# Division of the causal diagonal masking between GpSimd and VectorE in the first (global) attention layer

A Trainium2 kernel in raw Bass, reviewed for correctness before it was run.

## The reference

~~~python
import numpy as np
import jax
import jax.numpy as jnp
def _softmax(x, axis=-1):
    return jax.nn.softmax(x, axis=axis)
def _gelu(x):
    return jax.nn.gelu(x, approximate=True)
def _silu(x):
    return jax.nn.silu(x)
def _sigmoid(x):
    return jax.nn.sigmoid(x)
def _layernorm(x, axis=-1, eps=1e-05):
    m = jnp.mean(x, axis=axis, keepdims=True)
    v = jnp.var(x, axis=axis, keepdims=True)
    return (x - m) / jnp.sqrt(v + eps)
def _scatter_add(tgt, idx, src, axis=0):
    return tgt.at[idx].add(src)
def _segment_sum(src, seg, n):
    return jax.ops.segment_sum(src, seg, n)
kernel_name = 'mk_seq_postln_d1_jaxref_r8_4b2c8f'
def setup_inputs(seed: int=0):
    np.random.seed(seed)
    _w = jnp.asarray
    def _L0_attn_setup():
        import jax, jax.numpy as jnp
        import numpy as np
        D = 128
        H = 16
        KVH = 4
        HD = D // H
        LAT = 32
        WIN = 32
        B, S = (1, 256)
        BASE_G, BASE_L = (1000000.0, 10000.0)
        EPS = 1e-06
        def rmsnorm(x, w):
            return x * jax.lax.rsqrt(jnp.mean(x * x, axis=-1, keepdims=True) + EPS) * w
        def qk_norm(x):
            return x * jax.lax.rsqrt(jnp.mean(x * x, axis=-1, keepdims=True) + EPS)
        def rope(x, base):
            s, hd = (x.shape[-2], x.shape[-1])
            inv_freq = 1.0 / base ** (jnp.arange(0, hd, 2, dtype=jnp.float32) / hd)
            freqs = jnp.arange(s, dtype=jnp.float32)[:, None] * inv_freq[None, :]
            cos, sin = (jnp.cos(freqs), jnp.sin(freqs))
            xe, xo = (x[..., ::2], x[..., 1::2])
            out = jnp.stack([xe * cos - xo * sin, xe * sin + xo * cos], axis=-1)
            return out.reshape(x.shape)
        def split_heads(x, n_heads):
            b, s, _ = x.shape
            return x.reshape(b, s, n_heads, HD).transpose(0, 2, 1, 3)
        def repeat_kv(x):
            return jnp.repeat(x, H // KVH, axis=1)
        def sdpa(q, k, v, mask):
            scores = jnp.einsum('bhqd,bhkd->bhqk', q, k) / np.sqrt(HD).astype(np.float32)
            scores = jnp.where(mask, scores, jnp.float32(-1e+30))
            probs = jax.nn.softmax(scores, axis=-1)
            return jnp.einsum('bhqk,bhkd->bhqd', probs, v)
        def merge_heads(x):
            b, h, s, hd = x.shape
            return x.transpose(0, 2, 1, 3).reshape(b, s, h * hd)
        def global_latent_attn(x, wq, w_kv_down, w_k_up, w_v_up, wo):
            q = split_heads(x @ wq, H)
            latent = x @ w_kv_down
            k = split_heads(latent @ w_k_up, KVH)
            v = split_heads(latent @ w_v_up, KVH)
            q, k = (rope(q, BASE_G), rope(k, BASE_G))
            q, k = (qk_norm(q), qk_norm(k))
            k, v = (repeat_kv(k), repeat_kv(v))
            i = jnp.arange(x.shape[1])
            causal = i[:, None] >= i[None, :]
            return merge_heads(sdpa(q, k, v, causal)) @ wo
        def local_gqa_attn(x, wq, wk, wv, wo):
            q = split_heads(x @ wq, H)
            k = split_heads(x @ wk, KVH)
            v = split_heads(x @ wv, KVH)
            q, k = (rope(q, BASE_L), rope(k, BASE_L))
            q, k = (qk_norm(q), qk_norm(k))
            k, v = (repeat_kv(k), repeat_kv(v))
            i = jnp.arange(x.shape[1])
            diff = i[:, None] - i[None, :]
            mask = (diff >= 0) & (diff < WIN)
            return merge_heads(sdpa(q, k, v, mask)) @ wo
        key = jax.random.key(seed)
        ks = jax.random.split(key, 12)
        std = 0.02
        return {'hidden': jax.random.normal(ks[0], (B, S, D), dtype=jnp.float32), 'norm1_w': jnp.ones((D,), jnp.float32), 'norm2_w': jnp.ones((D,), jnp.float32), 'g_wq': jax.random.normal(ks[1], (D, H * HD), jnp.float32) * std, 'g_kv_down': jax.random.normal(ks[2], (D, LAT), jnp.float32) * std, 'g_k_up': jax.random.normal(ks[3], (LAT, KVH * HD), jnp.float32) * std, 'g_v_up': jax.random.normal(ks[4], (LAT, KVH * HD), jnp.float32) * std, 'g_wo': jax.random.normal(ks[5], (D, D), jnp.float32) * std, 'l_wq': jax.random.normal(ks[6], (D, H * HD), jnp.float32) * std, 'l_wk': jax.random.normal(ks[7], (D, KVH * HD), jnp.float32) * std, 'l_wv': jax.random.normal(ks[8], (D, KVH * HD), jnp.float32) * std, 'l_wo': jax.random.normal(ks[9], (D, D), jnp.float32) * std}
    _L0_attn_in = _L0_attn_setup()
    def _L0_ffn_setup():
        import jax, jax.numpy as jnp
        import numpy as np
        H = 128
        I = 256
        E = 8
        TOP_K = 2
        NUM_SHARED = 1
        key = jax.random.key(seed)
        ks = jax.random.split(key, 9)
        s = 0.02
        x = jax.random.normal(ks[0], (2, 256, H), dtype=jnp.float32)
        sg_w = jax.random.normal(ks[1], (I, H), dtype=jnp.float32) * s
        su_w = jax.random.normal(ks[2], (I, H), dtype=jnp.float32) * s
        sd_w = jax.random.normal(ks[3], (H, I), dtype=jnp.float32) * s
        router_w = jax.random.normal(ks[4], (E, H), dtype=jnp.float32) * s
        routing_bias = jnp.zeros((E,), dtype=jnp.float32)
        wg = jax.random.normal(ks[5], (E, I, H), dtype=jnp.float32) * s
        wu = jax.random.normal(ks[6], (E, I, H), dtype=jnp.float32) * s
        wd = jax.random.normal(ks[7], (E, H, I), dtype=jnp.float32) * s
        return {'x': x, 'sg_w': sg_w, 'su_w': su_w, 'sd_w': sd_w, 'router_w': router_w, 'routing_bias': routing_bias, 'wg': wg, 'wu': wu, 'wd': wd}
    _L0_ffn_in = _L0_ffn_setup()
    _d = {'L0_attn_hidden': _L0_attn_in['hidden'], 'L0_attn_norm1_w': _L0_attn_in['norm1_w'], 'L0_attn_norm2_w': _L0_attn_in['norm2_w'], 'L0_attn_g_wq': _L0_attn_in['g_wq'], 'L0_attn_g_kv_down': _L0_attn_in['g_kv_down'], 'L0_attn_g_k_up': _L0_attn_in['g_k_up'], 'L0_attn_g_v_up': _L0_attn_in['g_v_up'], 'L0_attn_g_wo': _L0_attn_in['g_wo'], 'L0_attn_l_wq': _L0_attn_in['l_wq'], 'L0_attn_l_wk': _L0_attn_in['l_wk'], 'L0_attn_l_wv': _L0_attn_in['l_wv'], 'L0_attn_l_wo': _L0_attn_in['l_wo'], 'L0_ffn_sg_w': _L0_ffn_in['sg_w'], 'L0_ffn_su_w': _L0_ffn_in['su_w'], 'L0_ffn_sd_w': _L0_ffn_in['sd_w'], 'L0_ffn_router_w': _L0_ffn_in['router_w'], 'L0_ffn_routing_bias': _L0_ffn_in['routing_bias'], 'L0_ffn_wg': _L0_ffn_in['wg'], 'L0_ffn_wu': _L0_ffn_in['wu'], 'L0_ffn_wd': _L0_ffn_in['wd']}
    _x0 = _d['L0_attn_hidden']
    _d['L0_attn_hidden'] = jax.random.normal(jax.random.fold_in(jax.random.key(seed), 1), (4, 1024, 128), dtype=_x0.dtype)
    del _x0
    return _d
def reference(L0_attn_hidden, L0_attn_norm1_w, L0_attn_norm2_w, L0_attn_g_wq, L0_attn_g_kv_down, L0_attn_g_k_up, L0_attn_g_v_up, L0_attn_g_wo, L0_attn_l_wq, L0_attn_l_wk, L0_attn_l_wv, L0_attn_l_wo, L0_ffn_sg_w, L0_ffn_su_w, L0_ffn_sd_w, L0_ffn_router_w, L0_ffn_routing_bias, L0_ffn_wg, L0_ffn_wu, L0_ffn_wd):
    def _L0_attn_ref(hidden, norm1_w, norm2_w, g_wq, g_kv_down, g_k_up, g_v_up, g_wo, l_wq, l_wk, l_wv, l_wo):
        import jax, jax.numpy as jnp
        import numpy as np
        D = 128
        H = 16
        KVH = 4
        HD = D // H
        LAT = 32
        WIN = 32
        B, S = (1, 256)
        BASE_G, BASE_L = (1000000.0, 10000.0)
        EPS = 1e-06
        def rmsnorm(x, w):
            return x * jax.lax.rsqrt(jnp.mean(x * x, axis=-1, keepdims=True) + EPS) * w
        def qk_norm(x):
            return x * jax.lax.rsqrt(jnp.mean(x * x, axis=-1, keepdims=True) + EPS)
        def rope(x, base):
            s, hd = (x.shape[-2], x.shape[-1])
            inv_freq = 1.0 / base ** (jnp.arange(0, hd, 2, dtype=jnp.float32) / hd)
            freqs = jnp.arange(s, dtype=jnp.float32)[:, None] * inv_freq[None, :]
            cos, sin = (jnp.cos(freqs), jnp.sin(freqs))
            xe, xo = (x[..., ::2], x[..., 1::2])
            out = jnp.stack([xe * cos - xo * sin, xe * sin + xo * cos], axis=-1)
            return out.reshape(x.shape)
        def split_heads(x, n_heads):
            b, s, _ = x.shape
            return x.reshape(b, s, n_heads, HD).transpose(0, 2, 1, 3)
        def repeat_kv(x):
            return jnp.repeat(x, H // KVH, axis=1)
        def sdpa(q, k, v, mask):
            scores = jnp.einsum('bhqd,bhkd->bhqk', q, k) / np.sqrt(HD).astype(np.float32)
            scores = jnp.where(mask, scores, jnp.float32(-1e+30))
            probs = jax.nn.softmax(scores, axis=-1)
            return jnp.einsum('bhqk,bhkd->bhqd', probs, v)
        def merge_heads(x):
            b, h, s, hd = x.shape
            return x.transpose(0, 2, 1, 3).reshape(b, s, h * hd)
        def global_latent_attn(x, wq, w_kv_down, w_k_up, w_v_up, wo):
            q = split_heads(x @ wq, H)
            latent = x @ w_kv_down
            k = split_heads(latent @ w_k_up, KVH)
            v = split_heads(latent @ w_v_up, KVH)
            q, k = (rope(q, BASE_G), rope(k, BASE_G))
            q, k = (qk_norm(q), qk_norm(k))
            k, v = (repeat_kv(k), repeat_kv(v))
            i = jnp.arange(x.shape[1])
            causal = i[:, None] >= i[None, :]
            return merge_heads(sdpa(q, k, v, causal)) @ wo
        def local_gqa_attn(x, wq, wk, wv, wo):
            q = split_heads(x @ wq, H)
            k = split_heads(x @ wk, KVH)
            v = split_heads(x @ wv, KVH)
            q, k = (rope(q, BASE_L), rope(k, BASE_L))
            q, k = (qk_norm(q), qk_norm(k))
            k, v = (repeat_kv(k), repeat_kv(v))
            i = jnp.arange(x.shape[1])
            diff = i[:, None] - i[None, :]
            mask = (diff >= 0) & (diff < WIN)
            return merge_heads(sdpa(q, k, v, mask)) @ wo
        x = hidden
        x = x + global_latent_attn(rmsnorm(x, norm1_w), g_wq, g_kv_down, g_k_up, g_v_up, g_wo)
        x = x + local_gqa_attn(rmsnorm(x, norm2_w), l_wq, l_wk, l_wv, l_wo)
        return x
    def _L0_ffn_ref(x, sg_w, su_w, sd_w, router_w, routing_bias, wg, wu, wd):
        import jax, jax.numpy as jnp
        import numpy as np
        H = 128
        I = 256
        E = 8
        TOP_K = 2
        NUM_SHARED = 1
        orig_shape = x.shape
        xt = x.reshape(-1, H)
        T = xt.shape[0]
        shared = jax.nn.silu(xt @ sg_w.T) * (xt @ su_w.T) @ sd_w.T
        shared = shared / NUM_SHARED
        logits = xt @ router_w.T + routing_bias
        probs = jax.nn.sigmoid(logits)
        topk_p, topk_idx = jax.lax.top_k(probs, TOP_K)
        topk_p = topk_p / jnp.sum(topk_p, axis=-1, keepdims=True)
        w = jnp.zeros((T, E), dtype=xt.dtype)
        w = w.at[jnp.arange(T)[:, None], topk_idx].add(topk_p)
        g = jnp.einsum('th,eih->tei', xt, wg)
        u = jnp.einsum('th,eih->tei', xt, wu)
        h = jax.nn.silu(g) * u
        y = jnp.einsum('tei,ehi->teh', h, wd)
        routed = jnp.einsum('te,teh->th', w, y)
        return (shared + routed).reshape(orig_shape)
    x = L0_attn_hidden
    x = _layernorm(x + _L0_attn_ref(x, L0_attn_norm1_w, L0_attn_norm2_w, L0_attn_g_wq, L0_attn_g_kv_down, L0_attn_g_k_up, L0_attn_g_v_up, L0_attn_g_wo, L0_attn_l_wq, L0_attn_l_wk, L0_attn_l_wv, L0_attn_l_wo), axis=-1)
    x = _layernorm(x + _L0_ffn_ref(x, L0_ffn_sg_w, L0_ffn_su_w, L0_ffn_sd_w, L0_ffn_router_w, L0_ffn_routing_bias, L0_ffn_wg, L0_ffn_wu, L0_ffn_wd), axis=-1)
    return x
_drawn_inputs = setup_inputs
def setup_inputs(seed=0):
    import zlib
    import numpy as np
    out = dict(_drawn_inputs(seed))
    spreads = {'L0_attn_norm1_w': (1.0, 0.6),
     'L0_attn_norm2_w': (1.0, 0.6),
     'L0_ffn_routing_bias': (0.0, 0.8)}
    factors = {'L0_attn_g_wq': 8.0,
     'L0_attn_g_kv_down': 8.0,
     'L0_attn_g_k_up': 8.0,
     'L0_attn_g_v_up': 8.0,
     'L0_attn_g_wo': 8.0,
     'L0_attn_l_wq': 8.0,
     'L0_attn_l_wk': 8.0,
     'L0_attn_l_wv': 7.999,
     'L0_attn_l_wo': 8.0,
     'L0_ffn_sg_w': 6.704,
     'L0_ffn_su_w': 6.511,
     'L0_ffn_sd_w': 6.453,
     'L0_ffn_router_w': 8.0,
     'L0_ffn_wg': 8.0,
     'L0_ffn_wu': 8.0,
     'L0_ffn_wd': 8.0}
    for name, (base, spread) in spreads.items():
        noise = np.random.default_rng([zlib.crc32(name.encode()), seed]).standard_normal(out[name].shape)
        drawn = base * np.exp(spread * noise) if base else spread * noise
        out[name] = jnp.asarray(drawn.astype(out[name].dtype))
    for name, factor in factors.items():
        out[name] = (out[name] * factor).astype(out[name].dtype)
    return out
~~~

## The kernel before

This version passed the check below.

Parts that the change does not touch are left out, as marked.

~~~python
from contextlib import ExitStack
import concourse.bass as bass
from concourse import mybir
F32 = mybir.dt.float32
U32 = mybir.dt.uint32
BF16 = mybir.dt.bfloat16
ALU = mybir.AluOpType
ACT = mybir.ActivationFunctionType
AX = mybir.AxisListType
P = 128
D = 128
HEADS, GROUPS, HD = 16, 4, 8
REP = HEADS // GROUPS
B, S = 4, 1024
TPB = S // P
TILES = B * TPB
WINDOW = 32
CT = 4
CN = CT * P
CHUNKS = TILES // CT
QK = (HEADS + GROUPS) * HD
KV = GROUPS * HD
PROJ = QK + KV
PARTS = 3
ROWS = PARTS * PARTS * HD
KPAD = 96
VW = 32
EXPERTS, FF = 8, 256
UNITS = (1 + EXPERTS) * FF // P
WEIGHTS = 2 * FF + FF // P * D
EXPERT_LOADS = 6
RMS_EPS, LN_EPS = 1e-6, 1e-5
BANK = 512
AHEAD = 2
def count(unit, per, nth):
    return (unit + AHEAD) * per + nth
def pair_count(c, par):
    return (c - par) * 8 + (AHEAD + 1) * 16
def prime(engine, semaphore, per):
    engine.nop().then_inc(semaphore, AHEAD * per)
def nth(steps, name):
    return steps.index(name) + 1
BATCH_CHUNKS = TPB // CT
PREPARE = [(0, "square"), (1, "sum"), (2, "invert"), (3, "refine"), (4, "scale", 0), (6, "scale", 1),
           (5, "turn_tokens", 0), (6, "move_tokens", 0), (7, "turn_tokens", 1), (8, "move_tokens", 1),
           (9, "project", 0, 0), (10, "rotate", 0, 0), (11, "project", 0, 1), (12, "rotate", 0, 1),
           (13, "project", 1, 0), (14, "rotate", 1, 0), (15, "project", 1, 1), (16, "rotate", 1, 1)]
PREPARE += [(13, "add", 0), (14, "square_heads", 0), (15, "sum_heads", 0), (16, "invert_heads", 0),
            (17, "normalise", 0), (18, "part1", 0), (19, "rest", 0), (20, "part23", 0),
            (18, "add", 1), (19, "square_heads", 1), (20, "sum_heads", 1), (21, "invert_heads", 1),
            (22, "normalise", 1), (24, "part1", 1), (25, "rest", 1), (26, "part23", 1),
            (21, "turn_parts", 0, 0), (22, "move_parts", 0, 0), (23, "turn_parts", 0, 1), (24, "move_parts", 0, 1),
            (27, "turn_parts", 1, 0), (28, "move_parts", 1, 0), (29, "turn_parts", 1, 1), (30, "move_parts", 1, 1),
            (24, "store", 0), (30, "store", 1)]
PREPARE_STEPS = 31
RING_SLOTS, RING_BANKS = 3, 2
TILE_SLOTS = (0, 3)
PROB_SLOTS = 6
TILE_PROBS = (0, 3, 5, 8)
PROB_BANKS = PROB_SLOTS * RING_BANKS
PV_LAG = 3
LAYERS = 2
RUNS = LAYERS * B
def slots_of_run(run):
    slots = []
    if run >= B:
        for qt in range(TPB):
            slots.append([("full", run, qt, qt, g, g * BANK) for g in range(3)])
            last = [("full", run, qt, qt, 3, 0)]
            if qt:
                last.append(("corner", run, qt, qt - 1, None, BANK))
            slots.append(last)
        return slots
    for qt in range(TPB):
        for kt in [qt] + list(range(qt)):
            for first in range(0, GROUPS, RING_BANKS):
                slots.append([("full", run, qt, kt, first + k, k * BANK) for k in range(RING_BANKS)])
    return slots
STACK_DMAS = 2 * PARTS * PARTS
def attention_layers(nc, st):
    x, ident, ident_bf, eps, q_dram, k_dram = (
        st[k] for k in ("x", "ident", "ident_bf", "rms_eps", "q_dram", "k_dram"))
    slots, first_slot = [], []
    for run in range(RUNS):
        first_slot.append(len(slots))
        slots += slots_of_run(run)
    first_slot.append(len(slots))
    N = len(slots)
    QTILES = RUNS * TPB
    q_of = lambda it: it[1] * TPB + it[2]
    last_of = {}
    for n, items in enumerate(slots):
        for it in items:
            last_of[q_of(it)] = n
    L1 = first_slot[B]
    assert L1 % RING_SLOTS == 0 and L1 % PROB_SLOTS == 0
    score_bank = [n % RING_SLOTS * RING_BANKS if n < L1 else TILE_SLOTS[(n - L1) % 2] for n in range(N)]
    prob_bank = [n % PROB_SLOTS * RING_BANKS if n < L1 else TILE_PROBS[(n - L1) % 4] for n in range(N)]
    score_ring = [RING_SLOTS if n < L1 else len(TILE_SLOTS) for n in range(N)]
    prob_ring = [PROB_SLOTS if n < L1 else len(TILE_PROBS) for n in range(N)]
    order = [q_of(it) for items in slots for it in items]
    weighed_upto = [sum(len(items) for items in slots[:n + 1]) for n in range(N)]
    tile_weighed = [len(order) - order[::-1].index(q) for q in range(QTILES)]
    run_weighed = [weighed_upto[first_slot[run + 1] - 1] for run in range(RUNS)]
    pool_masks, dve_masks, pool_upto, dve_upto = {}, {}, [], []
    for n, items in enumerate(slots):
        diagonal = [it for it in items if it[0] == "full" and it[2] == it[3]]
        if n >= L1 and (n - L1) % 2:
            pool_masks[n] = items
        elif diagonal:
            dve_masks[n] = diagonal
        pool_upto.append(sum(len(m) for m in pool_masks.values()))
        dve_upto.append(len(dve_masks))
    first_weighed = [min(n for n in range(N) if q_of(slots[n][0]) == q) + 1 + PV_LAG for q in range(QTILES)]
    stages_of_end, added_step = [], []
    for q in range(QTILES):
        pause = 2 if q < B * TPB and 3 <= q % TPB < TPB - 1 else 1
        begin = max(last_of[q] + PV_LAG + pause, added_step[-1] if q else 0)
        stages_of_end.append([begin, begin + pause, begin + 2 * pause])
        added_step.append(begin + 2 * pause)
    assert all(added_step[q] < first_weighed[q + 2] for q in range(QTILES - 2))
    def spare_bank(unit, step):
        if unit == RUNS - 1:
            return 2
        done = sum(added < step for added in added_step)
        limit = first_weighed[done + 1] if done + 1 < QTILES else step + 2
        return (done + 1) % 2 if step + 1 < limit else None
    bank_for = {}
    def plan(unit, begin):
        stages, shift = [], 0
        for when, name, *place in sorted(PREPARE, key=lambda stage: stage[0]):
            if name in ("turn_tokens", "project", "turn_parts"):
                while spare_bank(unit, begin + when + shift) is None:
                    shift += 1
                bank_for[unit, name, *place] = spare_bank(unit, begin + when + shift)
            stages.append((begin + when + shift, name, *place))
        return stages
    plans = [plan(0, -PREPARE_STEPS - 1)]
    for unit in range(1, RUNS):
        plans.append(plan(unit, max(plans[-1][-1][0] + 1, added_step[(unit - B + 1) * TPB - 1] + 1 if unit >= B else 0)))
    beside = {}
    for unit, stages in enumerate(plans):
        for when, *stage in stages:
            beside.setdefault(when, []).append((unit, *stage))
    planned = [stages[-1][0] + 1 for stages in plans]
    STEPS_ALL = range(plans[0][0][0], max(added_step[-1], max(beside)) + 1)
    POST = ["denominators", "heads", "heads_moved", "added"]
    ROPE = ["cosine", "sine_even", "sine_odd", "values"]
    NORM = ["head_sum", "head_mean", "head_square", "head_product", "head_factor", "head_scale", "normed"]
    SUM, SPLITS = 6, 3
    def layer(run):
        return run // B
    with ExitStack() as ctx:
        def sb(name, shape, dt=F32):
            return ctx.enter_context(nc.sbuf_tensor(name, shape, dt))
        def ps(name, shape, dt=F32):
            return ctx.enter_context(nc.psum_tensor(name, shape, dt))
        def sem(name):
            return ctx.enter_context(nc.semaphore(name))
        def two(name, shape, dt=F32):
            return [sb(f"{name}{p}", shape, dt) for p in range(2)]
        qs, ks, va, vc = (st[k] for k in ("qs", "ks", "va", "vc"))
        v_all = sb("v_all", [P, TILES, KV])
        prob = sb("prob", [P, PROB_BANKS * BANK])
        sums = sb("sums", [P, REP, P])
        rden = sb("rden", [P, REP, GROUPS])
        on = sb("on", [P, GROUPS, REP, HD])
        ot = sb("ot", [P, P])
        band, edge, window = sb("band", [P, P]), sb("edge", [P, WINDOW]), sb("window", [P, P])
        ps_s = ps("ps_s", [P, RING_SLOTS * RING_BANKS * BANK])
        ps_v = [ps(f"ps_v{p}", [P, REP, P]) for p in range(2)]
        def scores_at(n, at_col, width):
            first = score_bank[n] * BANK + at_col
            return ps_s[:, first:first + width]
        def probs_at(n, at_col, width):
            first = prob_bank[n] * BANK + at_col
            return prob[:, first:first + width]
        def side(bank):
            return ps_s[:, 5 * BANK:6 * BANK] if bank == 2 else ps_v[bank][:].rearrange("p r n -> p (r n)")
        def side_tokens(unit, c):
            return side(bank_for[unit, "turn_tokens", c])
        def side_projected(unit, c, h):
            return side(bank_for[unit, "project", c, h]).rearrange("p (t d) -> p t d", t=2)
        def side_parts(unit, c, h):
            return side(bank_for[unit, "turn_parts", c, h]).bitcast(BF16).rearrange("p (t i n) -> p t i n", t=2, n=P)
        mean, rstd, spare = (sb(n, [P, TPB]) for n in ("mean", "rstd", "spare"))
        xn, xt = sb("xn", [P, CT, D]), two("xt", [P, CN])
        tcos, tsin, roped = (sb(n, [P, CT * QK]) for n in ("tcos", "tsin", "roped"))
        squares = sb("squares", [P, 2 * CT * QK])
        sqh = [squares[:, c * CT * QK:(c + 1) * CT * QK] for c in range(2)]
        sq = squares[:, 0:TPB * D].rearrange("p (t d) -> p t d", d=D)
        hs, hi, head_spare = (sb(n, [P, CT * QK // HD]) for n in ("hs", "hi", "head_spare"))
        part = [sb(f"part{i}", [P, CT * QK], BF16) for i in range(PARTS)]
        zq, zk = two("zq", [P, PARTS, CN], BF16), sb("zk", [PARTS * KV, CN], BF16)
        masks_made, values, rows_cleared = sem("masks_made"), sem("values"), sem("rows_cleared")
        corners = [sem(f"corners{p}") for p in range(2)]
        stacks = [sem(f"stacks{p}") for p in range(2)]
        stored = [sem(f"stored{p}") for p in range(2)]
        scored, exped, masked, masked_dve, weighed = (
            sem(n) for n in ("scored", "exped", "masked", "masked_dve", "weighed"))
        post, sums_out, sums_turned, heads_turned, y_ready = (
            sem(n) for n in ("post", "sums_out", "sums_turned", "heads_turned", "y_ready"))
        squared, summed, logged, inverted = (sem(n) for n in ("squared", "summed", "logged", "inverted"))
# ... lines 204 to 221 left out
        def tiles_of(unit, c=None):
            first = unit % B * TPB
            return slice(first, first + TPB) if c is None else slice(first + c * CT, first + (c + 1) * CT)
        def at_every_step(attend, stages):
            for step in STEPS_ALL:
# ... lines 227 to 232 left out
        def _(sp):
# ... lines 234 to 237 left out
                sp.dma_start(q_dram[unit, :, :, part_of].rearrange("i r n -> r i n"), zq[c][:]
                             ).then_inc(stored[c], 16)
                sp.dma_start(k_dram[unit, :, part_of], zk[:]).then_inc(stored[c], 16)
            def load_stacks(run):
                par = run % 2
                for s in stored:
                    sp.wait_ge(s, 32 * (run + 1))
                if run >= 2:
                    sp.wait_ge(weighed, run_weighed[run - 2])
                for i in range(PARTS):
                    for j in range(PARTS):
                        rows = slice((i * PARTS + j) * HD, (i * PARTS + j + 1) * HD)
                        sp.dma_start(qs[par][rows, :, :], q_dram[run, i].rearrange("(h d) n -> d h n", d=HD)
                                     ).then_inc(stacks[par], 16)
                        sp.dma_start(ks[par][rows, :, :], k_dram[run, j * KV:(j + 1) * KV].rearrange(
                            "(g d) n -> d g n", d=HD)).then_inc(stacks[par], 16)
            def copy_corners(run):
                sp.wait_ge(values, run + 1)
                for g in range(GROUPS):
                    sp.dma_start(vc[run % 2][g * WINDOW:(g + 1) * WINDOW, :, g, :],
                                 va[run % 2][P - WINDOW:P, :, g, :]).then_inc(corners[run % 2], 16)
            def load_experts():
                for name in ("weights", "w_router", "bias", "rank", "multiples", "numbers"):
                    source = st["expert_ins"][name]
                    sp.dma_start(st[name][:], source if len(source.shape) > 1 else source.partition_broadcast(P)
                                 ).then_inc(st["experts_loaded"], 16)
                clear = st["x_rows"].rearrange("(p n) d -> p (n d)", p=P).rearrange("p (a n) -> p a n", n=D)
                sp.dma_start(clear, st["zeros"][:].unsqueeze(1).to_broadcast([P, clear.shape[1], D])
                             ).then_inc(rows_cleared, 16)
            transfers = [(when, 0, store, (unit, *stage[1:])) for unit, stages in enumerate(plans)
                         for when, *stage in stages if stage[0] == "store"]
            for run in range(RUNS):
                free = max(planned[run], first_slot[run - 1] + PV_LAG if run >= 2 else 0)
                transfers.append((free, 1, load_stacks, (run,)))
                if run >= B:
                    transfers.append((free, 2, copy_corners, (run,)))
            transfers.append((planned[1], 3, load_experts, ()))
            for _, _, transfer, where in sorted(transfers, key=lambda t: t[:2]):
                transfer(*where)
            sp.wait_ge(rows_cleared, 16)
        @block.gpsimd
        def _(pool):
            def scale(unit, c):
                k = chunk_of(unit, c)
                pool.wait_ge(summed, SUM * (unit + 1))
                after(pool, xt_turned, k)
                pool.tensor_tensor(xn[:], x[:, tiles_of(unit, c), :],
                                   rstd[:, c * CT:(c + 1) * CT].unsqueeze(2).to_broadcast([P, CT, D]),
                                   ALU.mult).then_inc(xn_ready, 1)
            def add(unit, c):
                k = chunk_of(unit, c)
                pool.wait_ge(rope, rope_value(k, 1, "sine_odd"))
                after(pool, norm, norm_value(k - 1, "normed"))
                pool.tensor_tensor(roped[:], tcos[:], tsin[:], ALU.add).then_inc(roped_ready, 1)
            def square_heads(unit, c):
                k = chunk_of(unit, c)
                pool.wait_ge(roped_ready, k + 1)
                after(pool, split, SPLITS * (k - 1))
                pool.tensor_tensor(sqh[c], roped[:], roped[:], ALU.mult).then_inc(head_squared, 1)
            def rest(unit, c):
                pool.wait_ge(split, SPLITS * chunk_of(unit, c) + 1)
                pool.tensor_tensor(sqh[c], sqh[c], part[0][:], ALU.subtract).then_inc(rest_ready, 1)
            def copy_values(run):
                par = run % 2
                pool.wait_ge(rope, rope_value(chunk_of(run, 1), 1, "values"))
                if run >= 2:
                    pool.wait_ge(weighed, run_weighed[run - 2])
                if run >= B + 2:
                    pool.wait_ge(corners[par], GROUPS * 16 * ((run - B) // 2))
                pool.tensor_copy(va[par][:, :, :, 0:HD],
                                 v_all[:, tiles_of(run), :].rearrange("p t (g d) -> p t g d", d=HD)
                                 ).then_inc(values, 1)
            for m in (band, window, edge):
                pool.memset(m[:], 1.0).then_inc(masks_made, 1)
            pool.wait_ge(masks_made, 3)
            for m in (band, window):
                pool.affine_select(out=m[:], in_=m[:], compare_op=ALU.is_ge, fill=0.0, base=0,
                                   pattern=[[1, P]], channel_multiplier=-1).then_inc(masks_made, 1)
            pool.wait_ge(masks_made, 5)
            pool.affine_select(out=window[:], in_=window[:], compare_op=ALU.is_ge, fill=0.0, base=WINDOW - 1,
                               pattern=[[-1, P]], channel_multiplier=1).then_inc(masks_made, 1)
            for g in range(GROUPS):
                pool.wait_ge(masks_made, 6 + g)
                rows = edge[g * WINDOW:(g + 1) * WINDOW, :]
                pool.affine_select(out=rows, in_=rows, compare_op=ALU.is_gt, fill=0.0, base=0,
                                   pattern=[[-1, WINDOW]], channel_multiplier=1).then_inc(masks_made, 1)
            pool.wait_ge(masks_made, 6 + GROUPS)
            copy_step = {max(planned[run], first_slot[run - 1] + PV_LAG if run >= 2 else 0): run
                         for run in range(RUNS)}
            def attend(step):
                if step - 1 in pool_masks:
                    n = step - 1
                    pool.wait_ge(exped, n + 1)
                    for it in pool_masks[n]:
                        full = it[0] == "full"
                        mask, width = (window, P) if full else (edge, WINDOW)
                        region = probs_at(n, it[5], REP * width).rearrange("p (r q) -> p r q", r=REP)
                        pool.tensor_tensor(region, region, mask[:].unsqueeze(1).to_broadcast([P, REP, width]),
                                           ALU.mult).then_inc(masked, 1)
                if step in copy_step:
                    copy_values(copy_step[step])
            at_every_step(attend, {"scale": scale, "add": add, "square_heads": square_heads, "rest": rest})
        @block.scalar
        def _(act):
            def square(unit):
                if unit < B:
                    act.wait_ge(st["x_loaded"][unit], 16)
                else:
                    act.wait_ge(post, post_value((unit - B + 1) * TPB - 1, "added"))
                after(act, split, 2 * SPLITS * unit)
                act.activation(sq, x[:, tiles_of(unit), :], ACT.Square).then_inc(squared, 1)
            def invert(unit):
                act.wait_ge(summed, SUM * unit + 2)
                after(act, xn_ready, 2 * unit)
                act.activation(rstd[:], mean[:], ACT.Ln).then_inc(logged, 1)
                act.wait_ge(logged, unit + 1)
                act.activation(rstd[:], rstd[:], ACT.Exp, scale=-0.5).then_inc(inverted, 1)
            def move_tokens(unit, c):
                k = chunk_of(unit, c)
                act.wait_ge(xt_turned, k + 1)
                after(act, projected, 2 * (k - 1))
                act.activation(xt[c][:], side_tokens(unit, c), ACT.Copy, scale=st["norm_w"][layer(unit)][:]
                               ).then_inc(xt_ready, 1)
            def invert_heads(unit, c):
                k = chunk_of(unit, c)
                act.wait_ge(norm, norm_value(k, "head_mean"))
                act.activation(hi[:], hs[:], ACT.Ln).then_inc(head_logged, 1)
                act.wait_ge(head_logged, k + 1)
                act.activation(hi[:], hi[:], ACT.Exp, scale=-0.5).then_inc(head_inverted, 1)
            def move_parts(unit, c, h):
                k = chunk_of(unit, c)
                act.wait_ge(turned, 2 * k + h + 1)
                after(act, stored[c], 32 * unit)
                after(act, stored[1 - c], 32 * (unit + c))
                act.activation(zq[c][:].rearrange("p i (t n) -> p t i n", n=P)[:, 2 * h:2 * h + 2],
                               side_parts(unit, c, h)[:, :, 0:PARTS, :], ACT.Copy).then_inc(parts_out, 1)
                act.activation(zk[:].rearrange("p (t n) -> p t n", n=P)[:, 2 * h:2 * h + 2],
                               side_parts(unit, c, h)[0:PARTS * KV, :, PARTS, :], ACT.Copy).then_inc(parts_out, 1)
            def attend(step):
                for q in range(B * TPB, QTILES):
                    if last_of[q] + PV_LAG == step:
                        act.wait_ge(weighed, tile_weighed[q])
                        act.wait_ge(sums_turned, q)
                        act.activation(sums[:], ps_v[q % 2][:], ACT.Copy).then_inc(sums_out, 1)
                if not 0 <= step < N:
                    return
                act.wait_ge(scored, step + 1)
                if step >= prob_ring[step]:
                    act.wait_ge(weighed, weighed_upto[step - prob_ring[step]])
                width = sum(REP * (P if it[0] == "full" else WINDOW) for it in slots[step])
                act.activation(probs_at(step, 0, width), scores_at(step, 0, width), ACT.Exp,
                               scale=HD ** -0.5).then_inc(exped, 1)
            nc.scalar.preload_act_table_set("natural_log_exp_and_others")
            at_every_step(attend, {"square": square, "invert": invert, "move_tokens": move_tokens,
                                   "invert_heads": invert_heads,
                                   "move_parts": move_parts})
        @block.vector
        def _(dve):
            def sum_squares(unit):
                dve.wait_ge(squared, unit + 1)
                dve.tensor_reduce(mean[:], sq, AX.X, ALU.add).then_inc(summed, 1)
                dve.wait_ge(summed, SUM * unit + 1)
                dve.tensor_scalar(mean[:], mean[:], 1.0 / D, RMS_EPS, ALU.mult, ALU.add).then_inc(summed, 1)
            def refine(value, of, spare, semaphore, done):
                steps = [(dve.tensor_tensor, spare, value, value, ALU.mult),
                         (dve.tensor_tensor, spare, spare, of, ALU.mult),
                         (dve.tensor_scalar, spare, spare, -0.5, 1.5, ALU.mult, ALU.add),
                         (dve.tensor_tensor, value, value, spare, ALU.mult)]
                for n, (instruction, *operands) in enumerate(steps):
                    if n:
                        dve.wait_ge(semaphore, done + n)
                    instruction(*operands).then_inc(semaphore, 1)
            def refine_tokens(unit):
                dve.wait_ge(inverted, unit + 1)
                refine(rstd[:], mean[:], spare[:], summed, SUM * unit + 2)
            def rotate(unit, c, h):
                k = chunk_of(unit, c)
                dve.wait_ge(projected, 2 * k + h + 1)
                after(dve, roped_ready, k)
                if unit >= B:
                    dve.wait_ge(values, unit - B + 1)
                pq = side_projected(unit, c, h)[:, :, 0:QK]
                half = pq.rearrange("p t (h i two) -> p t h i two", i=HD // 2, two=2)
                tile = c * CT + 2 * h
                cos, sin = st["cos"][layer(unit)], st["sin"][layer(unit)]
                cols = slice(2 * h * QK, 2 * (h + 1) * QK)
                cs = cos[:, tile:tile + 2, :].unsqueeze(2).to_broadcast([P, 2, QK // HD, HD])
                dve.tensor_tensor(tcos[:, cols].rearrange("p (t h d) -> p t h d", t=2, d=HD),
                                  pq.rearrange("p t (h d) -> p t h d", d=HD), cs, ALU.mult).then_inc(rope, 1)
                out = tsin[:, cols].rearrange("p (t h i two) -> p t h i two", t=2, i=HD // 2, two=2)
                sn = sin[:, tile:tile + 2, :].rearrange("p t (i two) -> p t i two", two=2)
# ... lines 429 to 479 left out
            def mask_slot(n):
                dve.wait_ge(exped, n + 1)
                at_col, width = dve_masks[n][0][5], len(dve_masks[n]) * REP
                mask = window if dve_masks[n][0][1] >= B else band
                region = probs_at(n, at_col, width * P).rearrange("p (r q) -> p r q", q=P)
                dve.tensor_tensor(region, region, mask[:].unsqueeze(1).to_broadcast([P, width, P]),
                                  ALU.mult).then_inc(masked_dve, 1)
            dve.wait_ge(masks_made, 6 + GROUPS)
# ... lines 488 to 503 left out
        def _(pe):
            reader = [None, None, (exped, L1)]
            def wait_for_reader(bank):
                if reader[bank]:
# ... lines 508 to 538 left out
            def score(n):
# ... lines 540 to 544 left out
                for kind, _, qt, kt, g, at_col in slots[n]:
                    if kind == "full":
                        last = pe.matmul(scores_at(n, at_col, REP * P).rearrange("p (r q) -> p r q", q=P),
                                         ks[par][:, g, kt * P:(kt + 1) * P],
# ... lines 549 to 551 left out
                    for h in range(GROUPS):
                        last = pe.matmul(scores_at(n, at_col, REP * WINDOW)[h * WINDOW:(h + 1) * WINDOW, :].rearrange(
                                             "p (r q) -> p r q", r=REP),
                                         ks[par][:, h, (kt + 1) * P - WINDOW:(kt + 1) * P],
                                         qs[par][:, h * REP:(h + 1) * REP, qt * P:qt * P + WINDOW],
                                         start=True, stop=True)
                last.then_inc(scored, 1)
            def weigh(m):
# ... lines 560 to 568 left out
                for n, it in [(n, it) for n in (m, m + 1) for it in slots[n]]:
                    kind, _, qt, kt, g, at_col = it
                    q = q_of(it)
                    first = kt == qt
                    if first and g == 0:
                        wait_for_reader(q % 2)
                    if kind == "full":
                        pe.matmul(ps_v[q % 2][g * VW:(g + 1) * VW, :, :], va[par][:, kt, g, :],
                                  probs_at(n, at_col, REP * P).rearrange("p (r q) -> p r q", q=P),
                                  start=first, stop=(qt == 0 if run >= B else kt == max(qt - 1, 0))
                                  ).then_inc(weighed, 1)
                        continue
                    for h in range(GROUPS):
                        last = pe.matmul(ps_v[q % 2][h * VW:(h + 1) * VW, :, 0:WINDOW], vc[par][:, kt, h, :],
                                         probs_at(n, at_col, REP * WINDOW).rearrange(
                                             "p (r q) -> p r q", r=REP), start=False, stop=True)
                    last.then_inc(weighed, 1)
# ... lines 586 to 601 left out
            def attend(step):
                if step in project_at:
                    project_heads(project_at[step])
                if 0 <= step < N:
                    score(step)
                if 0 <= step - PV_LAG < N and (step - PV_LAG) % 2:
                    weigh(step - PV_LAG - 1)
                if step in turn_at:
# ... lines 610 to 614 left out
HALVES = 2
HT = TILES // HALVES
HC = CHUNKS // HALVES
BLOCKS = 2 * HT + EXPERTS
PAIRS = HALVES * BLOCKS // 2
SHARED = HT // 2
FIRST_ROUTED, FIRST_LAST = SHARED, SHARED + PAIRS
ALL_PAIRS = FIRST_LAST + SHARED
SCAN = 8
RING = 4
LOOPS = {SHARED + 6: 5}
BEGIN_AT = {c: -10 + c for c in range(HC)} | dict(zip(range(HC, CHUNKS), (0, 1, 3, 4)))
PICK_AT = {0: {"logit": -4, "first": -3, "second": -3, "ranks": -2, "slots": -2, "blocks": -1, "weights": -1},
           1: {"logit": 7, "first": 8, "second": 9, "ranks": 10, "slots": 11, "blocks": 12, "weights": 13}}
END_AT = {f: SHARED + 26 + 4 * f for f in range(HC)} | dict(zip(range(HC, CHUNKS), (53, 56, 58, 60)))
STEPS = range(-10, 64)
def at_every_step(engine, work, load=None, take=None):
    step = STEPS[0]
    while step in STEPS:
        if step in LOOPS:
# ... lines 635 to 644 left out
            step += RING * LOOPS[step]
        else:
            work(step, 0)
            step += 1
def at(table, step, after=0):
    return [c for c, begin in table.items() if begin + after == step]
def expert_phase(nc, ins, out, st):
    x, ident = st["x"], st["ident"]
    weights, w_router, bias, rank = (st[k] for k in ("weights", "w_router", "bias", "rank"))
    R_DVE = ["sum", "mean", "center"]
    R_VAR = ["var", "var_eps"]
    P_DVE = ["logit", "one_plus", "prob", "top1", "is1", "place1", "first1", "pick1", "others",
# ... lines 657 to 660 left out
    F_DVE = ["weighted1", "sum1", "weighted2", "sum2", "mean", "center", "var", "var_eps", "result"]
    with ExitStack() as ctx:
        def sb(name, shape, dt=F32):
            return ctx.enter_context(nc.sbuf_tensor(name, shape, dt))
        def ps(name, shape, dt=F32):
            return ctx.enter_context(nc.psum_tensor(name, shape, dt))
        def sem(name):
            return ctx.enter_context(nc.semaphore(name))
# ... lines 669 to 702 left out
        y_rows = nc.dram_tensor("y_rows", [HALVES * BLOCKS * P, D], F32).ap()
# ... lines 704 to 722 left out
        def first_tile(pair):
            return 2 * pair if pair < SHARED else 2 * (pair - PAIRS)
        def ring_value(m, i):
            return (m // RING) * 16 + 32 + i * (16 // RING)
# ... lines 727 to 851 left out
        def _(dve):
# ... lines 853 to 864 left out
            def move_y(n, i):
                dve.wait_ge(downs, count(n + i, 1, 1))
                if routed(n):
                    m = n - FIRST_ROUTED
                    dve.wait_ge(y_stored[m % RING], ring_value(m, i) - 16)
                    dve.tensor_copy(y[m % RING][:], ps_y[:, 0:2, :]).then_inc(y_out, 1)
                else:
                    t = first_tile(n)
                    dve.tensor_tensor(acc[:, t:t + 2, :], token[:, t:t + 2, :], ps_y[:, 0:2, :], ALU.add
# ... lines 874 to 956 left out
            def combine(f, p):
                step = Steps(F_DVE, f_dve, lambda n: count(f, len(F_DVE), n))
                chunk = bass.ds((f) * CT, CT)
                dve.wait_ge(gathered[p], (f // 2 + 1) * 2 * CT * 16)
                dve.wait_ge(y_out, count(2 * f + 1 + (PAIRS if f >= HC else 0), 1, 1))
                for n in range(2):
                    g = gathered_y[p][n][:].rearrange("p (t d) -> p t d", d=D)
                    step(f"weighted{n + 1}", dve.tensor_tensor, g, g,
                         weight[:, chunk, n:n + 1].to_broadcast([P, CT, D]), ALU.mult)
                    step(f"sum{n + 1}", dve.tensor_tensor, ending[p][:], ending[p][:] if n else acc[:, chunk, :], g,
                         ALU.add)
                center(step, end_total[p], ending[p])
# ... lines 969 to 1001 left out
        def _(pe):
# ... lines 1003 to 1022 left out
            def gate_up(n, i, p):
# ... lines 1024 to 1027 left out
                for t, e in enumerate(weights_of):
                    tile = rows_t[p][:, t * P:(t + 1) * P] if routed(n) else \
                        tokens_t[:, (first_tile(n) + t) * P:(first_tile(n) + t + 1) * P]
                    last = pe.matmul(ps_gu[p][:, t, :], tile, weights[:, bass.ds(e, 2 * FF)],
# ... lines 1032 to 1095 left out
def setup_phase(nc, ins, st):
    with ExitStack() as ctx:
        down_t = ctx.enter_context(nc.sbuf_tensor("down_t", [32, D], F32))
        up = ctx.enter_context(nc.sbuf_tensor("up", [32, 2 * KV], F32))
        ps_w = ctx.enter_context(nc.psum_tensor("ps_w", [P, 2 * KV], F32))
        loaded, latent_loaded, made, folded = (
            ctx.enter_context(nc.semaphore(n)) for n in ("loaded", "latent_loaded", "made", "folded"))
# ... lines 1103 to 1159 left out
def program(nc, ins, out):
    with ExitStack() as ctx:
        def sb(name, shape, dt=F32):
            return ctx.enter_context(nc.sbuf_tensor(name, shape, dt))
# ... lines 1164 to 1173 left out
        st.update(
            weights=sb("weights", [P, (1 + EXPERTS) * WEIGHTS]),
            multiples=sb("multiples", [P, HT]), numbers=sb("numbers", [P, BLOCKS]), zeros=sb("zeros", [P, D]),
            expert_ins=ins, x_loaded=[ctx.enter_context(nc.semaphore(f"x_in_batch{b}")) for b in range(B)],
            padded=ctx.enter_context(nc.semaphore("padded")),
            x_rows=nc.dram_tensor("x_rows", [HALVES * BLOCKS * P, D], F32).ap(),
            w_router=sb("w_router", [P, EXPERTS]), bias=sb("bias", [P, EXPERTS]), rank=sb("rank", [P, EXPERTS]),
            experts_loaded=ctx.enter_context(nc.semaphore("experts_loaded")),
            hidden_tiles=ins["hidden"].rearrange("b (t p) d -> p (b t) d", p=P))
        with ExitStack() as both:
            st.update(
                qs=[both.enter_context(nc.sbuf_tensor(f"qs{p}", [KPAD, HEADS, S], BF16)) for p in range(2)],
                ks=[both.enter_context(nc.sbuf_tensor(f"ks{p}", [KPAD, GROUPS, S], BF16)) for p in range(2)],
                va=[both.enter_context(nc.sbuf_tensor(f"va{p}", [P, TPB, GROUPS, VW], F32)) for p in range(2)],
                vc=[both.enter_context(nc.sbuf_tensor(f"vc{p}", [P, TPB, GROUPS, VW], F32)) for p in range(2)],
                q_dram=nc.dram_tensor("q_parts", [RUNS, PARTS, HEADS * HD, S], BF16).ap(),
                k_dram=nc.dram_tensor("k_parts", [RUNS, PARTS * KV, S], BF16).ap())
# ... lines 1191 to 1199 left out
def kernel(**inputs):
# ... lines 1201 to 1223 left out
    ins = {k[3:]: nc.dram_tensor(k, v.shape, mybir.dt.from_np(v.dtype), kind="ExternalInput").ap()
           for k, v in arrays.items()}
    out = nc.dram_tensor("out", (B, S, D), F32, kind="ExternalOutput").ap()
# ... lines 1227 to 1229 left out
~~~

## The change

In the global layer each diagonal query/key tile fills two consecutive score slots, and VectorE masked both. The change gives the odd slot of each such pair to GpSimd, as the local layer already does, and leaves the even slot on VectorE, so the two engines share the work. GpSimd picks the causal `band` mask below `L1` and the sliding `window` from `L1` on. The existing `masked` and `masked_dve` counts are meant to carry the new split to TensorE.

~~~diff
--- before.py
+++ after.py
@@ -104,9 +104,9 @@
     run_weighed = [weighed_upto[first_slot[run + 1] - 1] for run in range(RUNS)]
     pool_masks, dve_masks, pool_upto, dve_upto = {}, {}, [], []
     for n, items in enumerate(slots):
         diagonal = [it for it in items if it[0] == "full" and it[2] == it[3]]
-        if n >= L1 and (n - L1) % 2:
+        if n % 2 and (n >= L1 or diagonal):
             pool_masks[n] = items
         elif diagonal:
             dve_masks[n] = diagonal
         pool_upto.append(sum(len(m) for m in pool_masks.values()))
@@ -329,9 +329,9 @@
                     n = step - 1
                     pool.wait_ge(exped, n + 1)
                     for it in pool_masks[n]:
                         full = it[0] == "full"
-                        mask, width = (window, P) if full else (edge, WINDOW)
+                        mask, width = (window if n >= L1 else band, P) if full else (edge, WINDOW)
                         region = probs_at(n, it[5], REP * width).rearrange("p (r q) -> p r q", r=REP)
                         pool.tensor_tensor(region, region, mask[:].unsqueeze(1).to_broadcast([P, REP, width]),
                                            ALU.mult).then_inc(masked, 1)
                 if step in copy_step:
~~~

## The check

The check is the build for the chip, then a run in the instruction-level simulator with its race detector on. The run must end, and the outputs must be finite and agree with the reference within bounds. The ways it can end:

A. it passes
B. a data race: two accesses to the same memory (SBUF, PSUM or DRAM) that nothing orders, a PSUM bank conflict among them
C. a semaphore race: a wait that different increments can meet, or an increment or clear that is not ordered with a wait and can change what the wait sees
D. deadlock or hang: instructions wait on each other for ever, whether the build finds the cycle, the simulator stops, or the run times out
E. NaN or inf turns up in an output or on the way
F. wrong values: finite, but they differ from the reference by more than the check allows
G. a read of memory that was never written or still holds another tile's data, or an access out of bounds
H. the build refuses the kernel: no space, an operand or instruction that the hardware rules do not allow, or a check of the builder such as low-precision accumulation
I. the chip stops the program with an error

## The review, before the run

**Which slots move.** In a global run, `slots_of_run` emits two slots per (qt, kt) pair, with groups 0–1 and then 2–3. A run has 2·36 = 72 slots, so every pair starts at an even n and `L1` = 288. With `n % 2 and (n >= L1 or diagonal)`, the odd half of each diagonal goes to GpSimd and the even half falls to the `elif`. No diagonal slot is dropped or masked twice. From `L1` on, `(n - L1) % 2` equals `n % 2` because `L1` is even, so the local layer is unchanged.

**Region and mask.** Both items of an odd global diagonal slot are "full" and diagonal, so `pool_masks[n] = items` masks nothing extra. Their offsets are 0 and `BANK`. Each `region` is 4·128 = 512 columns, so the two cover exactly what `ACT.Exp` wrote. `band` keeps q − k ≥ 0 with the key on the partition, and VectorE used the same tile for these slots. The choice `window if n >= L1 else band` agrees with `mask_slot`. Values should be identical.

**Mask initialisation.** GpSimd makes `band` itself. Increments are 3 + 2 + 1 + 4 = 10, and it waits for `6 + GROUPS` = 10 before the step loop. This is safe.

**ScalarE to GpSimd.** `pool.wait_ge(exped, n + 1)` orders the exponential before the in-place multiply. The two multiplies touch disjoint banks and no other engine masks that slot.

**GpSimd to TensorE.** Each item increments `masked` once, and `pool_upto` adds `len(m)`, which is 2 per new slot. The global layer adds 4·8·2 = 64 before the local layer's 4·(1 + 7·2) = 60. Later thresholds shift automatically because they come from the same cumulative list. `dve_upto` loses one per pair and follows likewise.

The wait itself is in the unseen head of `weigh`. It must wait on `masked` for `m < L1` too. Both lists are filled for every n, which suggests waits by `pool_upto[m + 1]` and `dve_upto[m + 1]`. A guard such as `run >= B` around the `masked` wait would leave TensorE reading `prob` while GpSimd writes it. This is the place that deserves the least trust.

**Reuse of prob.** ScalarE waits for `weighed_upto[step - prob_ring[step]]` before overwriting a bank. If `weigh` waited for `masked`, that also orders the GpSimd write before the overwrite. At the layer switch, slot `L1` uses banks 0–2, last held by slots `L1`−6 and `L1`−5, and it waits through `L1`−4. Slots `L1`+1 to `L1`+3 also wait past their banks' last holders.

**Deadlock.** GpSimd now waits on exponentials at step n + 1 in the global layer, among `scale`, `add`, `square_heads`, `rest` and `copy_values`.
- The exponential of n is ScalarE's step n and needs scores from TensorE's step n. Its prob reuse needs weighing of slot n − 6, at TensorE step n − 2 at the latest.
- TensorE consumes an odd slot n at step n + 3, two steps after the GpSimd mask.
- Preparation dependencies follow earlier step labels: `scale` at 4 comes after `refine` at 3, `add` at 13 after `rotate` at 12, and `rest` at 19 after `part1` at 18. Shifts in `plan` only accumulate, so they keep the order.
- - `copy_values` for run r waits for run r − 2's last weighing at `first_slot[run - 1] + 2` and is placed at least one step later.

No edge points to a later step.

**Semaphores.** `masked` has one incrementing engine, in program order, and is never cleared. Two increments in a row already occur in local odd slots (full plus corner).

**Build rules.** The instruction is the local layer's fp32 SBUF multiply with a broadcast mask, and no PSUM operand reaches GpSimd. The SBUF page says GpSimd and a VectorE instruction with two SBUF inputs contend for the shared port. That is an exclusive lock, so it costs time rather than correctness.

**Uninitialised data and numerics.** No new buffer appears, and multiplying finite exponentials by 0 or 1 cannot give NaN.

Chances: A 87%, B 6%, C 1%, D 3%, E 0.5%, F 1.5%, G 0.3%, H 0.5%, I 0.2%.

Forecast: A

## The result

The version passed the check.

## An earlier try

An earlier version of this change deadlocked:

~~~text
DeadlockException: Deadlock detected!
simulate(): machine quiescent with 29 timeline(s) still parked — deadlock:
  core 0 I-1907: parked on SemWait { wait: SyncWait { sync_type: semaphore, id: 123, ant_name: Some("weighed"), wait_mode: sem_ge_imm, wait_value: Some(610), wait_reg: None }, receive_overhead_ns: 4 }
  core 0 I-270: parked on SemWait { wait: SyncWait { sync_type: semaphore, id: 146, ant_name: Some("parts_out"), wait_mode: sem_ge_imm, wait_value: Some(44), wait_reg: None }, receive_overhead_ns: 0 }
  core 0 I-3122: parked on SemWait { wait: SyncWait { sync_type: semaphore, id: 127, ant_name: Some("heads_turned"), wait_mode: sem_ge_imm, wait_value: Some(38), wait_reg: None }, receive_overhead_ns: 7 }
  core 0 I-3124: parked on DeviceAcquire { device: Engine { engine: DVE, component: WAIT_STAGE }, role: OTHER, parts: DeviceParts { mask: 65535, mode: 0 } }
  core 0 I-3126: parked on DeviceAcquire { device: Engine { engine: DVE, component: WAIT_STAGE }, role: OTHER, parts: DeviceParts { mask: 65535, mode: 0 } }
  core 0 I-3128: parked on DeviceAcquire { device: Engine { engine: DVE, component: WAIT_STAGE }, role: OTHER, parts: DeviceParts { mask: 65535, mode: 0 } }
[cut]
~~~

From that version to this one:

~~~diff
--- before.py
+++ after.py
@@ -108,21 +108,20 @@
         if n % 2 and (n >= L1 or diagonal):
             pool_masks[n] = items
         elif diagonal:
             dve_masks[n] = diagonal
         pool_upto.append(sum(len(m) for m in pool_masks.values()))
         dve_upto.append(len(dve_masks))
     first_weighed = [min(n for n in range(N) if q_of(slots[n][0]) == q) + 1 + PV_LAG for q in range(QTILES)]
     stages_of_end, added_step = [], []
     for q in range(QTILES):
-        pause = 2 if q < B * TPB and q % TPB < TPB - 1 else 1
-        first_pause = pause if q % TPB else 1
-        begin = max(last_of[q] + PV_LAG + first_pause, added_step[-1] if q else 0)
+        pause = 2 if q < B * TPB and 3 <= q % TPB < TPB - 1 else 1
+        begin = max(last_of[q] + PV_LAG + pause, added_step[-1] if q else 0)
         stages_of_end.append([begin, begin + pause, begin + 2 * pause])
         added_step.append(begin + 2 * pause)
     assert all(added_step[q] < first_weighed[q + 2] for q in range(QTILES - 2))
     def spare_bank(unit, step):
         if unit == RUNS - 1:
             return 2
         done = sum(added < step for added in added_step)
         limit = first_weighed[done + 1] if done + 1 < QTILES else step + 2
         return (done + 1) % 2 if step + 1 < limit else None
~~~

## Which parts matter

Each of these was run through the same check:

- the change without its part at lines 108 to 108 (from `if n >= L1 and (n - L1) % 2:`) of the kernel before: passed the check
- the change without its part at lines 333 to 333 (from `mask, width = (window, P) if full else (edge, WINDOW)`) of the kernel before: gave wrong values ("output 0 (4, 1024, 128): relative error 2.992e-01 (under 2e-2 is asked for); farthest at (3, 109, 73): 0.11208922415971756 for 4.231024265289307")

## Why

**Slot choice.** A global run has 72 slots in pairs that begin at an even n, and `L1` = 288. `if n % 2 and (n >= L1 or diagonal):` therefore gives GpSimd the odd half of each diagonal pair, and the `elif` leaves VectorE the even half. Both items of such a slot are diagonal, so `pool_masks[n] = items` masks nothing extra. Dropping the whole `(n >= L1 or diagonal)` from the condition would put `band` on off-diagonal tiles that must stay whole (not run).

**Mask choice.** `window if n >= L1 else band` decides the values. With that part left out, the run ended with relative error 2.992e-01. `window` keeps only 0 ≤ q − k < 32, so groups 2 and 3 lose every older key of the diagonal tile. The farthest element, row 109 of batch 3, lies in query tile 0 and in those groups keeps only keys 78 to 109. The result stays finite because each query still has keys. With the condition left out instead, the kernel passed: `pool_masks` then holds only n ≥ `L1`, and the new expression always picks `window`.

**Order on `prob`.** ScalarE writes, and GpSimd follows `pool.wait_ge(exped, n + 1)`. Each item adds one to `masked`, and `pool_upto` counts items, two per new slot (64 over the layer). TensorE's wait must stand in the left-out head of `weigh`. The pass with the race detector on supports it, though its text is not printed. A wait restricted to the local layer would have left TensorE reading beside GpSimd's write (not run). ScalarE reuses a bank only after `weighed_upto[step - prob_ring[step]]`.

**The earlier deadlock.** That try already had the new slot condition; the shown difference is only the pauses. For query tiles 0, 1 and 2 of a global batch it put `added_step` at offsets 9, 14 and 20 from the batch's first slot. Here they are 7, 11 and 17. `spare_bank` then finds a bank at offsets 21–22, 29–32, 39–44, 51–58 and 65–74. The present pauses add 8, 12–14 and 18–20.

Carried through `plan`, the earlier try ends units 1 to 4 at steps 66, 138, 210 and 282. Unit 5 begins at 283 and turns tokens at 288 and 290. Its first projection is due at 292, and from 291 to the end of the local layer no bank is spare. It is thus planned after run 5's own first slot, `first_slot[5]` = 304.

In TensorE's order, `score(304)` comes before `weigh(300)` and the work of `heads_at` in the same step. Unit 5's projections and part turns come many steps later. Scoring run 5 needs its stacks. Those need the stores, and the stores need parts that TensorE has yet to turn. TensorE would so wait on its own later work.

The printed waits fit a stop there. `weighed` 610 is 576 + 34, the end of tile 38, which `weigh(300)` delivers. `heads_turned` 38 fits tile 37, whose end stages are at 303 to 305. `parts_out` 44 is unit 5's first chunk. TensorE's own parked line is cut and its wait in `score` is left out, so that link is inferred.

With the present pauses, units 1 to 6 end at 42, 87, 138, 186, 231 and 282. Unit 7 uses bank 2 and ends at 324, before its first slot at 336.

**Not settled.** No printed assertion compares a plan's end with `first_slot`. The earlier pauses with the old mask split were not run; the count above does not use the masks.

## On a chip

The pass does not show whether the split saves time on a chip: the Trainium skill's SBUF page has GpSimd and a VectorE instruction with two SBUF inputs contending for a shared port under an exclusive lock. That page makes it a matter of waiting, not of values. No run shown here measures this kernel on hardware.

## The review in hindsight

The forecast was right. The deciding steps were the parity count (72 slots per run, `L1` even), the two increments per slot matched against `pool_upto`, and the check that `band` below `L1` is the mask VectorE used there. The run without the mask choice confirms that this line carries the values. The review also named the hidden wait in `weigh` as the least trusted place, and the pass supports the guess it made.

One step claimed more than it checked: "Shifts in `plan` only accumulate, so they keep the order", followed by "No edge points to a later step." That covers order inside a unit. It does not compare the end of a unit's plan with `first_slot` of the run that consumes it, and the earlier try very probably failed there. Counting `spare_bank` windows would have closed it: units 1 to 6 each end before their run's first slot, the last at 282, and unit 7, on bank 2, ends at 324, before 336. Those lines were unchanged from a passing kernel, so the forecast did not suffer.

## What to carry to other kernels

When masking or similar work moves to another engine, check that every line which chose an operand, or took one layer's operand for granted, still chooses rightly for the new slots; here a wrong mask gave finite but wrong output. Count increments per item against the cumulative thresholds. When a planner places one engine's side work around its main work, compare the planned end of each unit with the first step that consumes it, since longer pauses can push the work past its own consumer and stop the engine.
